# A change to a kernel

A Trainium2 kernel in raw Bass for eight cores. Each change is traced through the code before it is run; then its result is given, and at the end why.

## The inputs

From the reference program:

~~~python
kernel_name = 'mk_seq_postln_d1_jaxref_4096_abcd1f'
def setup_inputs(seed: int = 0):
    np.random.seed(seed)
    _w = jnp.asarray
    def _L0_attn_setup():
        import jax, jax.numpy as jnp
        import numpy as np
        B, T, D = (1, 2048, 4096)
        H, G = (32, 8)
        HD = D // H
        REP = H // G
        KV_DIM = 2 * HD * G
        key = jax.random.key(seed)
        k0, k1, k2, k3 = jax.random.split(key, 4)
        x = jax.random.normal(k0, (B, T, D), dtype=jnp.float32)
        Wq = jax.random.normal(k1, (D, D), dtype=jnp.float32) * 0.02
        Wkv = jax.random.normal(k2, (D, KV_DIM), dtype=jnp.float32) * 0.02
        Wo = jax.random.normal(k3, (D, D), dtype=jnp.float32) * 0.02
        bo = jnp.zeros((D,), dtype=jnp.float32)
        return {'x': x, 'Wq': Wq, 'Wkv': Wkv, 'Wo': Wo, 'bo': bo}
    _L0_attn_in = _L0_attn_setup()
    def _L0_ffn_setup():
        import jax, jax.numpy as jnp
        import numpy as np
        B_, S, D_IN, D_OUT = (4, 2048, 4096, 4096)
        N, RANK, ALPHA = (8, 16, 32)
        SCALE = ALPHA / RANK
        key = jax.random.key(seed)
        kx, ka, kb, kw, kbias = jax.random.split(key, 5)
        x = jax.random.normal(kx, (B_, S, D_IN), dtype=jnp.float32)
        lora_A = jax.random.normal(ka, (N, RANK, D_IN), dtype=jnp.float32) * (1.0 / np.sqrt(D_IN))
        lora_B = jax.random.normal(kb, (N, D_OUT, RANK), dtype=jnp.float32) * (1.0 / np.sqrt(RANK))
        W = jax.random.normal(kw, (D_OUT, D_IN), dtype=jnp.float32) * (1.0 / np.sqrt(D_IN))
        bias = jax.random.normal(kbias, (D_OUT,), dtype=jnp.float32) * 0.01
        lora_weights = jnp.full((N,), 1.0 / N, dtype=jnp.float32)
        return {'x': x, 'lora_A': lora_A, 'lora_B': lora_B, 'W': W, 'bias': bias, 'lora_weights': lora_weights}
    _L0_ffn_in = _L0_ffn_setup()
    _d = {
        "L0_attn_x": _L0_attn_in["x"],
        "L0_attn_Wq": _L0_attn_in["Wq"],
        "L0_attn_Wkv": _L0_attn_in["Wkv"],
        "L0_attn_Wo": _L0_attn_in["Wo"],
        "L0_attn_bo": _L0_attn_in["bo"],
        "L0_ffn_lora_A": _L0_ffn_in["lora_A"],
        "L0_ffn_lora_B": _L0_ffn_in["lora_B"],
        "L0_ffn_W": _L0_ffn_in["W"],
        "L0_ffn_bias": _L0_ffn_in["bias"],
        "L0_ffn_lora_weights": _L0_ffn_in["lora_weights"],
    }
    _x0 = _d["L0_attn_x"]
    _d["L0_attn_x"] = jax.random.normal(jax.random.fold_in(jax.random.key(seed), 1), (4, 2048, 4096), dtype=_x0.dtype)
    del _x0
    return _d
~~~

## The kernel

This version passes the check below.

~~~python
import numpy as np
from contextlib import ExitStack
import concourse.bass as bass
import concourse.mybir as mybir
from concourse.bass_utils import run_bass_kernel_spmd
F32 = mybir.dt.float32
BF16 = mybir.dt.bfloat16
U8 = mybir.dt.uint8
AF = mybir.ActivationFunctionType
ALU = mybir.AluOpType
D = 4096
DC = 32
B = 4
T = 2048
TOK = 1024
H = 32
QTS = 8
NXT = 32
XW = 256
NB = 8
FW = 512
SM_SCALE = 1.0 / float(np.sqrt(128.0))
EPS = 1e-5
MASK_NEG = -1.0e30
LORA_SCALE = 2.0
SCRATCH = 4096
ARENA_BYTES = 223232
OFF_KV = 0
OFF_XM = 65536
OFF_WQ = 131072
OFF_CTX0 = 147456
OFF_S_BIG = (155648, 163840)
OFF_S_SMALL = 172032
OFF_P_BIG = (176128, 180224)
OFF_P_SMALL = (184320, 186368)
OFF_PT_BIG = (188416, 196608)
OFF_PT_SMALL = (203776, 206848)
OFF_MASK = 210944
OFF_SMALL = 212992
OFF_Q = (215040, 219136)
OFF_WKV = 147456
OFF_XT = (65536, 81920, 98304, 114688, 180224, 196608)
OFF_WB = (65536, 98304)
OFF_XCH = (131072, 133120, 135168, 137216)
OFF_BBC = (139264, 141312)
OFF_RST = (143360, 145408)
OFF_ROW = (155648, 172032)
OFF_YROW = (188416, 196608)
OFF_LBT32 = 155648
OFF_HB = 204800
OFF_LAT = 57344
OFF_LBTB = 215040
_CACHED = {}
TILE_ORDER = ([(t, e, jj) for t in range(3) for e in range(2) for jj in range(4)]
              + [(3, 1, jj) for jj in range(4)] + [(3, 0, jj) for jj in range(4)])
FIRST_TILES = (7, 0, 6, 1, 5, 2, 4, 3)
def x_slot(i):
    return (i + 2) % 6
def x_turn(i):
    return sum(1 for k in range(i) if x_slot(k) == x_slot(i))
def task_tile(n):
    return FIRST_TILES[n] if n < 8 else n % 8
def build_nc():
    nc = bass.Bass("TRN2", target_bir_lowering=False, dynamic_dma_scratch_size=SCRATCH)
    d_xs = nc.dram_tensor("xs", [NXT, 128, DC, XW], F32, kind="ExternalInput").ap()
    d_xo = nc.dram_tensor("xo", [QTS, NB, 128, FW], F32, kind="ExternalInput").ap()
    d_wq = nc.dram_tensor("wq", [H, 128, DC, 128], F32, kind="ExternalInput").ap()
    d_wo = nc.dram_tensor("wo", [NB, 128, DC, FW], F32, kind="ExternalInput").ap()
    d_wt = nc.dram_tensor("wt", [NB, 128, DC, FW], F32, kind="ExternalInput").ap()
    d_wkv = nc.dram_tensor("wkv", [128, DC, 512], F32, kind="ExternalInput").ap()
    d_lat = nc.dram_tensor("lat", [128, DC, 128], F32, kind="ExternalInput").ap()
    d_lbt = nc.dram_tensor("lbt", [128, D], F32, kind="ExternalInput").ap()
    d_lw = nc.dram_tensor("lw", [128, 1], F32, kind="ExternalInput").ap()
    d_bo = nc.dram_tensor("bo", [NB, FW], F32, kind="ExternalInput").ap()
    d_bi = nc.dram_tensor("bi", [NB, FW], F32, kind="ExternalInput").ap()
    d_mask = nc.dram_tensor("mask", [128, 384], F32, kind="ExternalInput").ap()
    d_out = nc.dram_tensor("out", [QTS, 128, D], F32, kind="ExternalOutput").ap()
    d_r1 = nc.dram_tensor("r1sc", [QTS, NB, 128, FW], F32, kind="Internal").ap()
    d_r2 = nc.dram_tensor("r2sc", [QTS, NB, 128, FW], F32, kind="Internal").ap()
    arena = nc.alloc_sbuf_tensor("arena", [128, ARENA_BYTES], U8).ap()
    def vbf(off, cols):
        return arena[:, off:off + 2 * cols].bitcast(BF16)
    def vf32(off, cols):
        return arena[:, off:off + 4 * cols].bitcast(F32)
    kv = vbf(OFF_KV, 32768).rearrange("p (g t w c) -> p g t w c", g=2, t=4, w=2)
    wkv = vbf(OFF_WKV, DC * 512)
    xt = [vbf(o, DC * XW) for o in OFF_XT]
    xm = vbf(OFF_XM, 4 * DC * XW).rearrange("p (s k c) -> p s k c", s=4, k=DC)
    wq = [vbf(OFF_WQ + 8192 * s, DC * 128) for s in range(2)]
    s_big = [vf32(o, 2048) for o in OFF_S_BIG]
    s_small = vf32(OFF_S_SMALL, 1024)
    p_big = [vbf(o, 2048) for o in OFF_P_BIG]
    p_small = [vbf(o, 1024) for o in OFF_P_SMALL]
    pt_big = [vbf(OFF_PT_BIG[0], 16 * 256), vbf(OFF_PT_BIG[1], 14 * 256)]
    pt_small = [vbf(OFF_PT_SMALL[0], 6 * 256), vbf(OFF_PT_SMALL[1], 8 * 256)]
    mask = vbf(OFF_MASK, 384)
    qb = [[vbf(OFF_Q[s] + 2048 * i, TOK) for i in range(2)] for s in range(2)]
    ctx0 = vbf(OFF_CTX0, 4 * TOK).rearrange("p (k c) -> p k c", k=4)
    ctxr = vbf(OFF_KV, 28 * TOK).rearrange("p (k c) -> p k c", k=28)
    def ctx(k):
        return ctx0[:, k, :] if k < 4 else ctxr[:, k - 4, :]
    wb = [vbf(o, DC * FW) for o in OFF_WB]
    xch = [vf32(o, FW) for o in OFF_XCH]
    bbc = [vf32(o, FW) for o in OFF_BBC]
    rst = [vf32(o, FW) for o in OFF_RST]
    row = [vf32(o, D) for o in OFF_ROW]
    yrow = [vbf(o, D) for o in OFF_YROW]
    lbt32 = vf32(OFF_LBT32, D)
    hb = vbf(OFF_HB, TOK)
    lat = vbf(OFF_LAT, DC * 128)
    lbtb = vbf(OFF_LBTB, D)
    small = vf32(OFF_SMALL, 512)
    bn = small[:, 0:384].rearrange("p (i b s) -> p i b s", i=QTS, b=NB)
    eps = small[:, 384:385]
    lw = small[:, 385:386]
    mv = small[:, 386:402].rearrange("p (i s) -> p i s", i=QTS)
    sd = small[:, 402:410]
    rstd = small[:, 410:418]
    nmr = small[:, 418:426]
    mx = small[:, 426:434]
    mx1 = small[:, 434:438]
    ls = small[:, 438:446]
    li = small[:, 446:454]
    with ExitStack() as es:
        P = [es.enter_context(nc.psum_tensor(f"P{i}", [128, 1024], F32))[:] for i in range(4)]
        names = (
            [f"x{i}" for i in range(6)] + [f"x0p{i}" for i in range(4)] + [f"wkv{i}" for i in range(4)]
            + ["wq0", "wq1", "mask", "ini", "lat", "lbt", "bbc0", "bbc1"]
            + [f"tr{i}" for i in range(4)]
            + [f"wb{s}{i}" for s in range(2) for i in range(4)]
            + [f"xch{i}" for i in range(4)] + ["rst0", "rst1", "row0", "row1", "r1c0", "r1c1", "yt0", "yt1", "out0", "out1"]
            + ["t_kv", "t_q", "t_s", "t_pv", "t_g", "t_h",
               "a_kv", "a_q", "a_exp", "a_ctx", "a_h", "a_sd", "a_y",
               "v_ini", "v_kv", "v_s", "v_l", "v_p", "v_xb", "v_r", "v_bn", "v_mv", "v_rs", "v_nm", "v_y", "v_lb"]
        )
        S = {n: es.enter_context(nc.semaphore(n)) for n in names}
        def kv_acc(i, a):
            return P[(i % 2) * 2 + a // 2][:, (a % 2) * 512:(a % 2) * 512 + 256]
        def s_ps(n):
            return P[n % 2]
        def q_ps(n):
            return P[2][:, (n % 2) * 512:(n % 2) * 512 + 512]
        PV_BIG = P[3][:, 0:256]
        PV_SMALL = P[3][:, 512:768]
        def step_tiles(d):
            return 7 - d % 4, d % 4
        def pieces(d):
            sb, ss = step_tiles(d)
            big, sml = (2 * sb + 2) * 128, (2 * ss + 2) * 128
            return [(0, sb, 0, 1024, 1), (0, ss, 0, sml, 0), (0, sb, 1024, big - 1024, 1),
                    (1, sb, 0, 1024, 3), (1, ss, 0, sml, 2), (1, sb, 1024, big - 1024, 3)]
        def q_task(n):
            p, r = n // 4, n % 4
            if p == 15:
                return 2 * p + r % 2, r // 2
            return 2 * p + r // 2, r % 2
        def pool_program(g):
            for c in range(4):
                g.dma_start(out=wkv.rearrange("p (k w) -> p k w", k=DC)[:, 8 * c:8 * c + 8, :],
                            in_=d_wkv[:, 8 * c:8 * c + 8, :]).then_inc(S["wkv%d" % c], 16)
                g.dma_start(out=xt[x_slot(0)].rearrange("p (k w) -> p k w", k=DC)[:, 8 * c:8 * c + 8, :],
                            in_=d_xs[0][:, 8 * c:8 * c + 8, :]).then_inc(S["x0p%d" % c], 16)
            for i in range(1, NXT):
                if i >= 6:
                    g.wait_ge(S["t_kv"], 4 * (i - 6) + 4)
                g.dma_start(out=xt[x_slot(i)].rearrange("p (k w) -> p k w", k=DC),
                            in_=d_xs[i]).then_inc(S["x%d" % x_slot(i)], 16)
                if i >= 26 and i < 28:
                    g.dma_start(out=wq[i - 26].rearrange("p (k w) -> p k w", k=DC),
                                in_=d_wq[i - 26]).then_inc(S["wq%d" % (i - 26)], 16)
            g.wait_ge(S["t_kv"], 4 * NXT)
            g.dma_start(out=mask, in_=d_mask).then_inc(S["mask"], 16)
            for h in range(2, H):
                g.wait_ge(S["t_q"], 2 * (h - 2) + 2)
                g.dma_start(out=wq[h % 2].rearrange("p (k w) -> p k w", k=DC),
                            in_=d_wq[h]).then_inc(S["wq%d" % (h % 2)], 16)
            for b in range(2 * NB):
                src = d_wo[b] if b < NB else d_wt[b - NB]
                dst = wb[b % 2].rearrange("p (k w) -> p k w", k=DC)
                if b == 0:
                    g.wait_ge(S["t_q"], 62)
                elif b == 1:
                    g.wait_ge(S["t_q"], 64)
                else:
                    g.wait_ge(S["t_g"], 8 * (b - 1))
                for c in range(4):
                    g.dma_start(out=dst[:, 8 * c:8 * c + 8, :],
                                in_=src[:, 8 * c:8 * c + 8, :]).then_inc(S["wb%d%d" % (b % 2, c)], 16)
                if b == 2:
                    g.wait_ge(S["t_pv"], 128)
                    g.dma_start(out=lat.rearrange("p (k w) -> p k w", k=DC), in_=d_lat).then_inc(S["lat"], 16)
        def pe_program(t):
            for i in range(NXT):
                x = xt[x_slot(i)]
                if i == 0:
                    for c in range(4):
                        t.wait_ge(S["wkv%d" % c], 16)
                        t.wait_ge(S["x0p%d" % c], 16)
                        for a in range(4):
                            for kc in range(8 * c, 8 * c + 8):
                                if a < 2:
                                    mm = t.matmul(kv_acc(i, a), wkv[:, kc * 512 + a * 128:kc * 512 + a * 128 + 128],
                                                  x[:, kc * XW:(kc + 1) * XW], start=(kc == 0), stop=(kc == DC - 1))
                                else:
                                    mm = t.matmul(kv_acc(i, a), x[:, kc * XW + (a - 2) * 128:kc * XW + (a - 1) * 128],
                                                  wkv[:, kc * 512 + 256:kc * 512 + 512], start=(kc == 0), stop=(kc == DC - 1))
                            if c == 3:
                                mm.then_inc(S["t_kv"], 1)
                    continue
                t.wait_ge(S["x%d" % x_slot(i)], 16 * (x_turn(i) + (0 if x_slot(i) == x_slot(0) else 1)))
                for a in range(4):
                    if i >= 2 and a < 2:
                        t.wait_ge(S["a_kv"], 2 * (i - 2) + a + 1)
                    if i >= 2 and a >= 2:
                        t.wait_ge(S["v_kv"], 2 * (i - 2) + a - 1)
                    for kc in range(DC):
                        if a < 2:
                            mm = t.matmul(kv_acc(i, a), wkv[:, kc * 512 + a * 128:kc * 512 + a * 128 + 128],
                                          x[:, kc * XW:(kc + 1) * XW], start=(kc == 0), stop=(kc == DC - 1))
                        else:
                            mm = t.matmul(kv_acc(i, a), x[:, kc * XW + (a - 2) * 128:kc * XW + (a - 1) * 128],
                                          wkv[:, kc * 512 + 256:kc * 512 + 512], start=(kc == 0), stop=(kc == DC - 1))
                    mm.then_inc(S["t_kv"], 1)
            def q_products():
                for n in range(64):
                    h, hf = q_task(n)
                    t.wait_ge(S["wq%d" % (h % 2)], 16 * (h // 2 + 1))
                    if n < 2:
                        t.wait_ge(S["a_kv"], 2 * NXT)
                        t.wait_ge(S["v_kv"], 2 * NXT)
                    else:
                        t.wait_ge(S["a_q"], n - 1)
                    out = q_ps(n).rearrange("p (s c) -> p s c", s=2)
                    for kc in range(DC):
                        mm = t.matmul(out, wq[h % 2][:, kc * 128:(kc + 1) * 128], xm[:, 2 * hf:2 * hf + 2, kc, :],
                                      start=(kc == 0), stop=(kc == DC - 1))
                        if kc == DC - 1:
                            mm.then_inc(S["t_q"], 1)
                        yield
            def g_products(n, k0, k1):
                b, i = n // 8, task_tile(n)
                out = q_ps(n)
                if k0 == 0:
                    if n < 2:
                        t.wait_ge(S["a_q"], 64)
                    else:
                        t.wait_ge(S["v_r"], n - 1)
                for kc in range(k0, k1):
                    if n % 8 == 0 and kc % 8 == 0:
                        t.wait_ge(S["wb%d%d" % (b % 2, kc // 8)], 16 * (b // 2 + 1))
                    if n < 8 and kc == 30:
                        t.wait_ge(S["a_ctx"], 2 * (60 + min(i, 7 - i)) + (1 if i >= 4 else 2))
                    if b == NB and kc == 0:
                        t.wait_ge(S["yt%d" % (i % 2)], 32 * (i // 2 + 1))
                    last = kc == DC - 1 and b < NB
                    mm = t.matmul(out, ctx(kc)[:, i * 128:(i + 1) * 128], wb[b % 2][:, kc * FW:(kc + 1) * FW],
                                  start=(kc == 0), stop=last)
                    if last:
                        mm.then_inc(S["t_g"], 1)
                    yield
                if b >= NB:
                    if n == 8 * NB:
                        t.wait_ge(S["v_lb"], 1)
                        t.wait_ge(S["a_h"], 1)
                    if n == 8 * NB + 4:
                        t.wait_ge(S["a_h"], 2)
                    t.matmul(out, hb[:, i * 128:(i + 1) * 128], lbtb[:, (b - NB) * FW:(b - NB + 1) * FW],
                             start=False, stop=True).then_inc(S["t_g"], 1)
                    yield
            def some(products, n):
                for _ in range(n):
                    next(products)
            def pv(d, small_one):
                p = d // 4
                g = p // 2
                sb, ss = step_tiles(d)
                if small_one:
                    tile, out, pt = ss, PV_SMALL, pt_small[d % 2]
                    t.wait_ge(S["tr0"], 16 * (d + 1))
                    t.wait_ge(S["tr2"], 16 * (d + 1))
                    if d >= 1:
                        t.wait_ge(S["a_ctx"], 2 * (d - 1) + 2)
                else:
                    tile, out, pt = sb, PV_BIG, pt_big[d % 2]
                    t.wait_ge(S["tr1"], 16 * (d + 1))
                    t.wait_ge(S["tr3"], 16 * (d + 1))
                    if d >= 1:
                        t.wait_ge(S["a_ctx"], 2 * (d - 1) + 1)
                for kc in range(2 * tile + 2):
                    mm = t.matmul(out, kv[:, g // 4, g % 4, 1, kc * 128:(kc + 1) * 128], pt[:, kc * 256:(kc + 1) * 256],
                                  start=(kc == 0), stop=(kc == 2 * tile + 1))
                mm.then_inc(S["t_pv"], 1)
            def scores(d, c):
                hh, tile, k0, nk, _ = pieces(d)[c]
                n = 6 * d + c
                p = d // 4
                g = p // 2
                if n < 2:
                    t.wait_ge(S["a_kv"], 2 * NXT)
                    t.wait_ge(S["v_kv"], 2 * NXT)
                else:
                    t.wait_ge(S["v_s"], n - 1)
                if d % 4 == 0 and c == 0:
                    t.wait_ge(S["a_q"], 4 * p + 4)
                for w0 in range(0, nk, 512):
                    w1 = min(nk, w0 + 512)
                    masked = c % 3 != 0 and w1 == nk
                    mm = t.matmul(s_ps(n)[:, w0:w1], qb[p % 2][hh][:, tile * 128:(tile + 1) * 128],
                                  kv[:, g // 4, g % 4, 0, k0 + w0:k0 + w1], start=True, stop=not masked)
                if c % 3 != 0:
                    if n == 1:
                        t.wait_ge(S["mask"], 16)
                    mm = t.matmul(s_ps(n)[:, nk - 256:nk], mask[:, 256:384], mask[:, 0:256], start=False, stop=True)
                mm.then_inc(S["t_s"], 1)
            q = q_products()
            some(q, 128)
            early = [g_products(0, 0, 30), g_products(1, 0, 30), g_products(0, 30, 32), g_products(1, 30, 32)]
            for d in range(64):
                for c in range(6):
                    scores(d, c)
                    if d < 60:
                        some(q, (4, 4, 6, 6, 4, 8)[c])
                    elif d < 62:
                        some(early[d - 60], 5)
                    elif d == 62 and c >= 4:
                        some(early[c - 2], 2)
                    if d >= 2 and c < 2:
                        pv(d - 2, c == 1)
            pv(62, False)
            pv(62, True)
            for n in range(2, 4):
                some(g_products(n, 0, 32), 32)
            pv(63, False)
            pv(63, True)
            for n in range(4, 64):
                some(g_products(n, 0, 32), 32)
            for n in range(64, 128):
                if n in (64, 68):
                    hf = (n - 64) // 4
                    t.wait_ge(S["lat"], 16)
                    t.wait_ge(S["yt0"], 32 * (2 + 2 * hf))
                    t.wait_ge(S["yt1"], 32 * (2 + 2 * hf))
                    for kc in range(DC):
                        mm = t.matmul(P[0][:, hf * 512:hf * 512 + 512], lat[:, kc * 128:(kc + 1) * 128],
                                      ctx(kc)[:, hf * 512:hf * 512 + 512], start=(kc == 0), stop=(kc == DC - 1))
                    mm.then_inc(S["t_h"], 1)
                some(g_products(n, 0, 32), 33)
        def act_program(sc):
            for i in range(NXT):
                t, e, jj = TILE_ORDER[i]
                for a in range(2):
                    sc.wait_ge(S["t_kv"], 4 * i + a + 1)
                    dst = kv[:, a, t, 0, :].rearrange("p (k c) -> p k c", k=16)[:, 4 * jj + e:4 * jj + e + 3:2, :]
                    sc.copy(dst, kv_acc(i, a).rearrange("p (u c) -> p u c", u=2)).then_inc(S["a_kv"], 1)
            def q_out(n):
                h, hf = q_task(n)
                p = h // 2
                sc.wait_ge(S["t_q"], n + 1)
                if n % 4 == 0 and p >= 2:
                    sc.wait_ge(S["t_s"], 24 * (p - 1))
                sc.copy(qb[p % 2][h % 2][:, hf * 512:hf * 512 + 512], q_ps(n)).then_inc(S["a_q"], 1)
            def ctx_out(d, small_one):
                p = d // 4
                sb, ss = step_tiles(d)
                tile, src = (ss, PV_SMALL) if small_one else (sb, PV_BIG)
                sc.wait_ge(S["t_pv"], 2 * d + (2 if small_one else 1))
                k = 2 * p
                both = ctx0[:, k:k + 2, :] if k < 4 else ctxr[:, k - 4:k - 2, :]
                sc.copy(both[:, :, tile * 128:(tile + 1) * 128],
                        src.rearrange("p (u c) -> p u c", u=2)).then_inc(S["a_ctx"], 1)
            def exp_row(d, cls):
                sb, ss = step_tiles(d)
                hh = cls // 2
                last_piece = (1, 2, 4, 5)[cls]
                n = (2 * ss + 2) * 128 if cls % 2 == 0 else (2 * sb + 2) * 128
                src = s_small if cls % 2 == 0 else s_big[hh]
                dst = p_small[hh] if cls % 2 == 0 else p_big[hh]
                col = (d % 2) * 4 + cls
                sc.wait_ge(S["v_s"], 6 * d + last_piece + 1)
                if d >= 1:
                    sc.wait_ge(S["tr%d" % cls], 16 * d)
                sc.activation(dst[:, 0:n], src[:, 0:n], AF.Exp, bias=mx[:, col:col + 1], scale=-1.0,
                              accum_out=ls[:, col:col + 1]).then_inc(S["a_exp"], 1)
            for n in range(4):
                q_out(n)
            for d in range(64):
                if d >= 2:
                    ctx_out(d - 2, False)
                exp_row(d, 0)
                if d >= 2:
                    ctx_out(d - 2, True)
                exp_row(d, 1)
                exp_row(d, 2)
                exp_row(d, 3)
                if d < 60:
                    q_out(4 + d)
            for d in (62, 63):
                ctx_out(d, False)
                ctx_out(d, True)
            for i in range(QTS):
                sc.wait_ge(S["v_mv"], i + 1)
                sc.activation(sd[:, i:i + 1], mv[:, i, 1:2], AF.Sqrt, bias=eps, scale=1.0).then_inc(S["a_sd"], 1)
                sc.wait_ge(S["v_nm"], i + 1)
                if i >= 2:
                    sc.wait_ge(S["yt%d" % (i % 2)], 32 * (i // 2))
                sc.activation(yrow[i % 2][:, 2048:4096], row[i % 2][:, 2048:4096], AF.Identity,
                              bias=nmr[:, i:i + 1], scale=rstd[:, i:i + 1]).then_inc(S["a_y"], 1)
            for hf in range(2):
                sc.wait_ge(S["t_h"], hf + 1)
                sc.copy(hb[:, hf * 512:hf * 512 + 512], P[0][:, hf * 512:hf * 512 + 512]).then_inc(S["a_h"], 1)
            for i in range(QTS):
                sc.wait_ge(S["v_mv"], QTS + i + 1)
                sc.activation(sd[:, i:i + 1], mv[:, i, 1:2], AF.Sqrt, bias=eps, scale=1.0).then_inc(S["a_sd"], 1)
                sc.wait_ge(S["v_nm"], QTS + i + 1)
                sc.activation(row[i % 2][:, 2048:4096], row[i % 2][:, 2048:4096], AF.Identity,
                              bias=nmr[:, i:i + 1], scale=rstd[:, i:i + 1]).then_inc(S["a_y"], 1)
        def dve_program(v):
            v.memset(eps, EPS).then_inc(S["v_ini"], 1)
            for i in range(NXT):
                t, e, jj = TILE_ORDER[i]
                for u in range(2):
                    kc = 2 * (2 * jj + u) + e
                    v.wait_ge(S["t_kv"], 4 * i + 2 + u + 1)
                    v.tensor_copy(kv[:, :, t, 1, kc * 128:(kc + 1) * 128],
                                  kv_acc(i, 2 + u).rearrange("p (g c) -> p g c", g=2)).then_inc(S["v_kv"], 1)
            def shifted(d, c):
                hh, tile, k0, nk, cls = pieces(d)[c]
                n = 6 * d + c
                col = (d % 2) * 4 + cls
                v.wait_ge(S["t_s"], n + 1)
                if cls == 0 and d >= 1:
                    v.wait_ge(S["a_exp"], 4 * (d - 1) + 3)
                if cls == 2:
                    v.wait_ge(S["a_exp"], 4 * d + 1)
                if cls % 2 == 1 and k0 == 0 and d >= 1:
                    v.wait_ge(S["a_exp"], 4 * (d - 1) + cls + 1)
                if cls % 2 == 1 and k0 == 0:
                    v.tensor_scalar(s_big[hh][:, 0:1024], s_ps(n)[:, 0:1024], -SM_SCALE, None, ALU.mult, ALU.min,
                                    accum_out=mx1[:, cls:cls + 1]).then_inc(S["v_s"], 1)
                elif cls % 2 == 1:
                    v.wait_ge(S["v_s"], n - 1)
                    v.tensor_scalar(s_big[hh][:, 1024:1024 + nk], s_ps(n)[:, 0:nk], -SM_SCALE, mx1[:, cls:cls + 1],
                                    ALU.mult, ALU.min, accum_out=mx[:, col:col + 1]).then_inc(S["v_s"], 1)
                else:
                    v.tensor_scalar(s_small[:, 0:nk], s_ps(n)[:, 0:nk], -SM_SCALE, None, ALU.mult, ALU.min,
                                    accum_out=mx[:, col:col + 1]).then_inc(S["v_s"], 1)
            def inverse(d, cls):
                col = (d % 2) * 4 + cls
                v.wait_ge(S["a_exp"], 4 * d + cls + 1)
                v.reciprocal(li[:, col:col + 1], ls[:, col:col + 1]).then_inc(S["v_l"], 1)
            def normed(d, cls):
                sb, ss = step_tiles(d)
                hh = cls // 2
                n = (2 * ss + 2) * 128 if cls % 2 == 0 else (2 * sb + 2) * 128
                p = p_small[hh] if cls % 2 == 0 else p_big[hh]
                col = (d % 2) * 4 + cls
                v.wait_ge(S["v_l"], 4 * d + cls + 1)
                v.tensor_scalar_mul(p[:, 0:n], p[:, 0:n], li[:, col:col + 1]).then_inc(S["v_p"], 1)
            for d in range(64):
                shifted(d, 0)
                if d >= 1:
                    inverse(d - 1, 2)
                shifted(d, 1)
                if d >= 1:
                    normed(d - 1, 2)
                    inverse(d - 1, 3)
                shifted(d, 2)
                if d >= 1:
                    normed(d - 1, 3)
                inverse(d, 0)
                shifted(d, 3)
                normed(d, 0)
                if d == 63:
                    g_out(v, 0)
                shifted(d, 4)
                inverse(d, 1)
                shifted(d, 5)
                normed(d, 1)
                if d == 63:
                    g_out(v, 1)
            inverse(63, 2)
            normed(63, 2)
            inverse(63, 3)
            normed(63, 3)
            for n in range(2, 128):
                if n == 16:
                    v.wait_ge(S["lbt"], 16)
                    v.wait_ge(S["ini"], 16)
                    v.tensor_scalar(lbtb, lbt32, lw, LORA_SCALE, ALU.mult, ALU.mult).then_inc(S["v_lb"], 1)
                g_out(v, n)
                b, i = n // 8, task_tile(n)
                if b % NB == NB - 1:
                    rows_out(v, b // NB, i)
        def g_out(v, n):
            b, i = n // 8, task_tile(n)
            x = xch[n % 4]
            v.wait_ge(S["xch%d" % (n % 4)], 16 * (n // 4 + 1))
            if n % 8 == 0:
                v.wait_ge(S["bbc%d" % (b % 2)], 16 * (b // 2 + 1))
            if b >= NB:
                if n == 8 * NB:
                    v.wait_ge(S["v_rs"], QTS)
                v.tensor_scalar(x, x, mv[:, i, 0:1], rstd[:, i:i + 1],
                                ALU.subtract, ALU.mult).then_inc(S["v_xb"], 1)
                v.wait_ge(S["v_xb"], xb_count(n) - 1)
            v.tensor_tensor(x, x, bbc[b % 2], ALU.add).then_inc(S["v_xb"], 1)
            dst = row[i % 2][:, 3584:4096] if b % NB == NB - 1 else rst[n % 2]
            v.wait_ge(S["t_g"], n + 1)
            if b % NB != NB - 1:
                before = stores_before(n)
                if before:
                    v.wait_ge(S["rst%d" % (n % 2)], 16 * before)
            elif b == NB - 1:
                if i >= 2:
                    v.wait_ge(S["a_y"], i - 1)
                    v.wait_ge(S["r1c%d" % (i % 2)], 16 * (i // 2))
            elif i < 2:
                v.wait_ge(S["a_y"], QTS)
                v.wait_ge(S["r1c%d" % i], 64)
            else:
                v.wait_ge(S["out%d" % (i % 2)], 32 * (i // 2))
            v.wait_ge(S["v_xb"], xb_count(n))
            v.tensor_tensor(dst, q_ps(n), x, ALU.add).then_inc(S["v_r"], 1)
            v.wait_ge(S["v_r"], n + 1)
            v.bn_stats(bn[:, i, b % NB, :], dst).then_inc(S["v_bn"], 1)
        def xb_count(n):
            return n + 1 if n < 64 else 64 + 2 * (n - 63)
        def stores_before(n):
            return sum(1 for k in range(n) if k % 2 == n % 2 and (k // 8) % NB != NB - 1)
        def rows_out(v, ln, i):
            m = QTS * ln + i
            v.wait_ge(S["v_bn"], 64 * ln + 56 + i + 1)
            v.bn_aggr(mv[:, i, :], bn[:, i, :, :]).then_inc(S["v_mv"], 1)
            v.wait_ge(S["a_sd"], m + 1)
            v.reciprocal(rstd[:, i:i + 1], sd[:, i:i + 1]).then_inc(S["v_rs"], 1)
            v.wait_ge(S["v_rs"], m + 1)
            v.wait_ge(S["row%d" % (i % 2)], 16 * (4 * ln + i // 2 + 1))
            v.scalar_tensor_tensor(nmr[:, i:i + 1], mv[:, i, 0:1], -1.0, rstd[:, i:i + 1],
                                   ALU.mult, ALU.mult).then_inc(S["v_nm"], 1)
            dst = row[i % 2] if ln else yrow[i % 2]
            if not ln and i >= 2:
                v.wait_ge(S["yt%d" % (i % 2)], 32 * (i // 2))
            v.tensor_scalar(dst[:, 0:2048], row[i % 2][:, 0:2048], mv[:, i, 0:1], rstd[:, i:i + 1],
                            ALU.subtract, ALU.mult).then_inc(S["v_y"], 1)
        def sp_program(sy):
            sy.dma_start(out=lw, in_=d_lw).then_inc(S["ini"], 16)
            def turned(d, cls):
                sb, ss = step_tiles(d)
                hh = cls // 2
                tile = ss if cls % 2 == 0 else sb
                nk = 2 * tile + 2
                src = p_small[hh] if cls % 2 == 0 else p_big[hh]
                dst = pt_small[d % 2] if cls % 2 == 0 else pt_big[d % 2]
                sy.wait_ge(S["v_p"], 4 * d + cls + 1)
                if d >= 2:
                    sy.wait_ge(S["t_pv"], 2 * (d - 2) + (2 if cls % 2 == 0 else 1))
                out = dst[:, 0:nk * 256].rearrange("p (k u c) -> p k u c", u=2, c=128)[:, :, hh, :]
                sy.dma_start_transpose(out=out, in_=src[:, 0:nk * 128]).then_inc(S["tr%d" % cls], 16)
            def residual(n):
                b, i = n // 8, task_tile(n)
                if n == 0:
                    sy.wait_ge(S["t_q"], 64)
                if n == 64:
                    sy.wait_ge(S["rst0"], 16 * 28)
                    sy.wait_ge(S["rst1"], 16 * 28)
                if n == 120:
                    sy.wait_ge(S["r1c0"], 64)
                    sy.wait_ge(S["r1c1"], 64)
                src = d_xo[i, b] if b < NB else d_r1[i, b - NB]
                sy.dma_start(out=xch[n % 4], in_=src).then_inc(S["xch%d" % (n % 4)], 16)
            def bias(b):
                src = d_bo[b:b + 1, :] if b < NB else d_bi[b - NB:b - NB + 1, :]
                sy.dma_start(out=bbc[b % 2], in_=src.broadcast_to([128, FW])).then_inc(S["bbc%d" % (b % 2)], 16)
            def row_in(ln, i):
                src = d_r2 if ln else d_r1
                sy.dma_start(out=row[i % 2][:, 0:3584].rearrange("p (b c) -> p b c", b=7),
                             in_=src[i, 0:7].rearrange("b p c -> p b c")).then_inc(S["row%d" % (i % 2)], 16)
            for d in range(64):
                if d == 60:
                    for n in range(4):
                        residual(n)
                    bias(0)
                    bias(1)
                for cls in range(4):
                    turned(d, cls)
            sy.wait_ge(S["a_exp"], 256)
            sy.dma_start(out=lbt32, in_=d_lbt).then_inc(S["lbt"], 16)
            for n in range(128):
                b, i = n // 8, task_tile(n)
                ln = b // NB
                sy.wait_ge(S["v_r"], n + 1)
                if b % NB != NB - 1:
                    sy.dma_start(out=(d_r2 if ln else d_r1)[i, b % NB], in_=rst[n % 2]).then_inc(S["rst%d" % (n % 2)], 16)
                elif b == NB - 1:
                    sy.dma_start(out=d_r1[i, b], in_=row[i % 2][:, 3584:4096]).then_inc(S["r1c%d" % (i % 2)], 16)
                if n + 4 < 128:
                    residual(n + 4)
                if n % 8 == 7 and b + 2 < 2 * NB:
                    bias(b + 2)
                if n == 55 or n == 119:
                    sy.wait_ge(S["rst0"], 16 * 28 * (1 + ln))
                    sy.wait_ge(S["rst1"], 16 * 28 * (1 + ln))
                    if ln == 0:
                        sy.wait_ge(S["v_lb"], 1)
                        sy.wait_ge(S["t_pv"], 128)
                    else:
                        sy.wait_ge(S["a_y"], QTS)
                        sy.wait_ge(S["v_y"], QTS)
                    row_in(ln, 0)
                    row_in(ln, 1)
                if b % NB == NB - 1:
                    m = QTS * ln + i
                    sy.wait_ge(S["v_y"], m + 1)
                    if ln == 0:
                        sy.wait_ge(S["a_y"], m + 1)
                        sy.dma_start_transpose(out=ctx0[:, :, i * 128:(i + 1) * 128],
                                               in_=yrow[i % 2][:, 0:512]).then_inc(S["yt%d" % (i % 2)], 16)
                        sy.dma_start_transpose(out=ctxr[:, :, i * 128:(i + 1) * 128],
                                               in_=yrow[i % 2][:, 512:4096]).then_inc(S["yt%d" % (i % 2)], 16)
                    else:
                        sy.dma_start(out=d_out[i][:, 0:2048], in_=row[i % 2][:, 0:2048]).then_inc(S["out%d" % (i % 2)], 16)
                        sy.wait_ge(S["a_y"], m + 1)
                        sy.dma_start(out=d_out[i][:, 2048:4096], in_=row[i % 2][:, 2048:4096]).then_inc(S["out%d" % (i % 2)], 16)
                        if i + 2 < QTS:
                            sy.wait_ge(S["out%d" % (i % 2)], 32 * (i // 2 + 1))
                    if i + 2 < QTS:
                        row_in(ln, i + 2)
            sy.wait_ge(S["out0"], 128)
            sy.wait_ge(S["out1"], 128)
        with nc.Block() as block:
            @block.gpsimd
            def _(g):
                pool_program(g)
            @block.sync
            def _(sy):
                sp_program(sy)
            @block.tensor
            def _(t):
                pe_program(t)
            @block.vector
            def _(v):
                dve_program(v)
            @block.scalar
            def _(sc):
                act_program(sc)
    return nc
def _stage_inputs(L0_attn_x, L0_attn_Wq, L0_attn_Wkv, L0_attn_Wo, L0_attn_bo,
                  L0_ffn_lora_A, L0_ffn_lora_B, L0_ffn_W, L0_ffn_bias,
                  L0_ffn_lora_weights):
    f32 = np.float32
    x = np.asarray(L0_attn_x, f32)
    Wq = np.asarray(L0_attn_Wq, f32)
    Wkv = np.asarray(L0_attn_Wkv, f32)
    Wo = np.asarray(L0_attn_Wo, f32)
    bo = np.asarray(L0_attn_bo, f32)
    lA = np.asarray(L0_ffn_lora_A, f32)
    lB = np.asarray(L0_ffn_lora_B, f32)
    W = np.asarray(L0_ffn_W, f32)
    bi = np.asarray(L0_ffn_bias, f32)
    lw = np.asarray(L0_ffn_lora_weights, f32)
    wt = np.ascontiguousarray(W.T.reshape(DC, 128, NB, FW).transpose(2, 1, 0, 3))
    lat = np.ascontiguousarray(lA.reshape(128, D).T.reshape(DC, 128, 128).transpose(1, 0, 2))
    lbt = np.ascontiguousarray(lB.transpose(0, 2, 1).reshape(128, D))
    lwr = np.ascontiguousarray(np.repeat(lw, 16).reshape(128, 1))
    bo_r = np.ascontiguousarray(bo.reshape(NB, FW))
    bi_r = np.ascontiguousarray(bi.reshape(NB, FW))
    wq_h = Wq.reshape(DC, 128, H, 128).transpose(2, 1, 0, 3)
    wo_h = Wo.reshape(H, 128, D)
    xb = x.reshape(B, 16, 128, DC, 128)
    in_maps = []
    rows_by_core = []
    for c in range(8):
        bq = c // 2
        odd = c % 2
        perm = [b for b in range(B) if b != bq] + [bq]
        order = [gl * 16 + perm[t] * 4 + r for gl in range(2) for t in range(4) for r in range(4)]
        rows = np.concatenate([np.arange(128) + 128 * (2 * s + odd) for s in range(QTS)])
        rows_by_core.append(rows)
        xs = np.empty((NXT, 128, DC, XW), f32)
        for i, (t, e, jj) in enumerate(TILE_ORDER):
            par = odd if e == 0 else 1 - odd
            for u in range(2):
                blk = 2 * (2 * jj + u) + par
                xs[i, :, :, u * 128:(u + 1) * 128] = xb[perm[t], blk].transpose(2, 1, 0)
        if odd == 0:
            wq = np.ascontiguousarray(wq_h[order])
            wo = np.ascontiguousarray(wo_h[order].reshape(DC, 128, NB, FW).transpose(2, 1, 0, 3))
            cols = np.concatenate([np.arange(128) + 512 * bq + 128 * k for k in (0, 2, 1, 3)])
            wkv = np.ascontiguousarray(Wkv[:, cols].reshape(DC, 128, 512).transpose(1, 0, 2))
        xo = np.ascontiguousarray(x[bq][rows].reshape(QTS, 128, NB, FW).transpose(0, 2, 1, 3))
        mask = np.zeros((128, 384), f32)
        mask[:, 0:128] = np.where(np.arange(128)[None, :] <= np.arange(128)[:, None],
                                    np.float32(0.0), np.float32(MASK_NEG))
        mask[:, 128:256] = 0.0 if odd else MASK_NEG
        mask[:, 256:384] = np.eye(128, dtype=f32)
        in_maps.append({
            "xs": xs, "xo": xo, "wq": wq, "wo": wo, "wt": wt, "wkv": wkv,
            "lat": lat, "lbt": lbt, "lw": lwr, "bo": bo_r, "bi": bi_r, "mask": mask,
        })
    return in_maps, rows_by_core
def kernel(**inputs):
    in_maps, rows_by_core = _stage_inputs(**inputs)
    if "nc" not in _CACHED:
        _CACHED["nc"] = build_nc()
    nc = _CACHED["nc"]
    res = run_bass_kernel_spmd(nc, in_maps, core_ids=list(range(8)))
    out = np.empty((B, T, D), np.float32)
    for c in range(8):
        out[c // 2, rows_by_core[c], :] = np.asarray(res.results[c]["out"]).reshape(TOK, D)
    return out
~~~

## The check

Each version is built for the chip and then run in the instruction-level simulator with its race detector on. The run must end, and the outputs must be finite and agree with the reference within bounds. A version can fail by a data race, a semaphore race, a deadlock, NaN or inf, wrong values, a read of memory that it has not written, or a refusal by the build. The simulator fills memory that was never written with NaN and refuses most reads of bytes that still belong to an earlier tile.

## Change 1, to the kernel above

~~~diff
--- before.py
+++ after.py
@@ -127,7 +127,7 @@
             [f"x{i}" for i in range(6)] + [f"x0p{i}" for i in range(4)] + [f"wkv{i}" for i in range(4)]
             + ["wq0", "wq1", "mask", "ini", "lat", "lbt", "bbc0", "bbc1"]
             + [f"tr{i}" for i in range(4)]
-            + [f"wb{s}{i}" for s in range(2) for i in range(4)]
+            + [f"wb{s}{i}" for s in range(2) for i in range(8)]
             + [f"xch{i}" for i in range(4)] + ["rst0", "rst1", "row0", "row1", "r1c0", "r1c1", "yt0", "yt1", "out0", "out1"]
             + ["t_kv", "t_q", "t_s", "t_pv", "t_g", "t_h",
                "a_kv", "a_q", "a_exp", "a_ctx", "a_h", "a_sd", "a_y",
@@ -154,6 +154,10 @@
             if p == 15:
                 return 2 * p + r % 2, r // 2
             return 2 * p + r // 2, r % 2
+        def wq_piece(g, h, c):
+            dst = wq[h % 2].rearrange("p (k w) -> p k w", k=DC)
+            g.dma_start(out=dst[:, 4 * c:4 * c + 4, :],
+                        in_=d_wq[h][:, 4 * c:4 * c + 4, :]).then_inc(S["wq%d" % (h % 2)], 16)
         def pool_program(g):
             for c in range(4):
                 g.dma_start(out=wkv.rearrange("p (k w) -> p k w", k=DC)[:, 8 * c:8 * c + 8, :],
@@ -166,14 +170,16 @@
                 g.dma_start(out=xt[x_slot(i)].rearrange("p (k w) -> p k w", k=DC),
                             in_=d_xs[i]).then_inc(S["x%d" % x_slot(i)], 16)
                 if i >= 26 and i < 28:
-                    g.dma_start(out=wq[i - 26].rearrange("p (k w) -> p k w", k=DC),
-                                in_=d_wq[i - 26]).then_inc(S["wq%d" % (i - 26)], 16)
+                    for c in range(8):
+                        wq_piece(g, i - 26, c)
             g.wait_ge(S["t_kv"], 4 * NXT)
             g.dma_start(out=mask, in_=d_mask).then_inc(S["mask"], 16)
             for h in range(2, H):
                 g.wait_ge(S["t_q"], 2 * (h - 2) + 2)
-                g.dma_start(out=wq[h % 2].rearrange("p (k w) -> p k w", k=DC),
-                            in_=d_wq[h]).then_inc(S["wq%d" % (h % 2)], 16)
+                for c in range(8):
+                    if h >= 4:
+                        g.wait_ge(S["t_s"], 6 * (2 * h - 6) + c)
+                    wq_piece(g, h, c)
             for b in range(2 * NB):
                 src = d_wo[b] if b < NB else d_wt[b - NB]
                 dst = wb[b % 2].rearrange("p (k w) -> p k w", k=DC)
@@ -183,9 +189,14 @@
                     g.wait_ge(S["t_q"], 64)
                 else:
                     g.wait_ge(S["t_g"], 8 * (b - 1))
-                for c in range(4):
-                    g.dma_start(out=dst[:, 8 * c:8 * c + 8, :],
-                                in_=src[:, 8 * c:8 * c + 8, :]).then_inc(S["wb%d%d" % (b % 2, c)], 16)
+                for c in range(8):
+                    if b == 0:
+                        g.wait_ge(S["t_s"], 6 * 59 + 3 * c)
+                    if b == 1 and c == 0:
+                        for cls in range(4):
+                            g.wait_ge(S["tr%d" % cls], 16 * 64)
+                    g.dma_start(out=dst[:, 4 * c:4 * c + 4, :],
+                                in_=src[:, 4 * c:4 * c + 4, :]).then_inc(S["wb%d%d" % (b % 2, c)], 16)
                 if b == 2:
                     g.wait_ge(S["t_pv"], 128)
                     g.dma_start(out=lat.rearrange("p (k w) -> p k w", k=DC), in_=d_lat).then_inc(S["lat"], 16)
@@ -224,7 +235,7 @@
             def q_products():
                 for n in range(64):
                     h, hf = q_task(n)
-                    t.wait_ge(S["wq%d" % (h % 2)], 16 * (h // 2 + 1))
+                    t.wait_ge(S["wq%d" % (h % 2)], 128 * (h // 2 + 1))
                     if n < 2:
                         t.wait_ge(S["a_kv"], 2 * NXT)
                         t.wait_ge(S["v_kv"], 2 * NXT)
@@ -246,8 +257,8 @@
                     else:
                         t.wait_ge(S["v_r"], n - 1)
                 for kc in range(k0, k1):
-                    if n % 8 == 0 and kc % 8 == 0:
-                        t.wait_ge(S["wb%d%d" % (b % 2, kc // 8)], 16 * (b // 2 + 1))
+                    if n % 8 == 0 and kc % 4 == 0:
+                        t.wait_ge(S["wb%d%d" % (b % 2, kc // 4)], 16 * (b // 2 + 1))
                     if n < 8 and kc == 30:
                         t.wait_ge(S["a_ctx"], 2 * (60 + min(i, 7 - i)) + (1 if i >= 4 else 2))
                     if b == NB and kc == 0:
~~~

### Trace

1. The diff, hunk by hunk.
- Names: `range(4)` becomes `range(8)` for `wb{s}{i}`, eight more semaphores.
- `wq_piece` is new: four of the 32 k-chunks of `wq[h % 2]`, +16 on `wq0`/`wq1`.
- The first two heads (at `i` = 26, 27) load as eight pieces each.
- Heads 2..31 load as eight pieces; for `h >= 4` each waits on `t_s >= 6 * (2 * h - 6) + c`.
- `wb` loads go in eight pieces. For `b == 0` each piece waits on `t_s >= 6 * 59 + 3 * c`; for `b == 1` there is one group of waits on `tr0..tr3`.
- PE: the `wq` wait becomes `128 * (h // 2 + 1)`.
- PE: the `wb` waits move to `kc % 4 == 0` and index `kc // 4`.

2. Names. The old list has 14 + 8 + 4 + 8 + 14 + 26 = 74 semaphores, so the new one has 82, below the 256 on the core, of which some are reserved. `wb00..wb07` and `wb10..wb17` exist, and indices `c` and `kc // 4` both run 0..7. That closes the names.

3. `wq_piece`. The destination is `wq[h % 2]` viewed as [128, 32, 128], chunks 4c..4c+3; the source `d_wq[h]` has the same shape. It casts fp32 to bf16 from the GpSimd queue, which is the queue that the Trainium skill requires for a casting DMA. Eight pieces cover chunks 0..31. Eight times 16 is 128 per head, and head h is load number h // 2 on its semaphore, so `128 * (h // 2 + 1)` is exact: head 0 gives 128, head 31 gives 128 * 16 = 2048.

4. Can a partial sum of pieces satisfy that wait wrongly? Pieces of head h+2 are issued only after `t_q >= 2 * h + 2`, which means that the PE has already passed the full count for head h. The only increments in flight on one semaphore therefore belong to one head, and the wait takes the full total. For head 30, products n = 60 and 62 both wait on 2048, and no later load touches that slot. Overwriting is also covered: head 31 waits on `t_q >= 60`, and products 58 and 59 are head 29's last. No fault here.

5. Can the `t_s` waits on heads 4..31 stall the PE? After the first `some(q, 128)` products 0..3 are done. Step d then issues product 4 + d, its first part after `scores(d, 0)`.
- Head 4: product 8 is at d = 4. The last piece needs t_s >= 6 * 2 + 7 = 19, reached by `scores(3, 0)`. Fine.
- Head 17: product 34 is at d = 30. The last piece needs 6 * 28 + 7 = 175 = 6 * 29 + 1, reached at d = 29. Fine.
- Head 30: product 60 is at d = 56; it needs 6 * 54 + 7 = 331, reached by `scores(55, 0)`. Fine.
- Head 31: `q_task(61)` with p = 15, r = 1 gives head 31, half 0, so it is needed at d = 57. The last piece needs 6 * 56 + 7 = 343. `scores(57, 0)` brings the count to 6 * 57 + 1 = 343, and it is issued before product 61 asks for `wq1`. The bound is met with nothing to spare. Its `t_q >= 60` comes from product 59 at d = 55.

6. The `b == 0` block: the Pool queue first waits on `t_q >= 62`, which product 61 meets at d = 57. Then piece c waits on `t_s >= 354 + 3 * c`: 354, 357, 360, 363, 366, 369, 372, 375 for c = 0..7.

Does the PE ask for a piece before its count is reached? The first consumer is `early[0] = g_products(0, 0, 30)`, run by `some(early[d - 60], 5)` at d = 60, five products after each `scores(60, c)`. With n = 0, `n % 8 == 0`, so every fourth kc waits on `wb0(kc // 4)` >= 16. Run by hand, where t_s after `scores(60, k)` is 361 + k:
- k = 0: t_s = 361; kc 0..4, pieces 0 and 1, needing 357. Met.
- k = 1: t_s = 362; kc 5..9, piece 2, needing 360. Met.
- k = 2: t_s = 363; kc 10..14, piece 3 (kc = 12), needing 363. Met exactly.
- k = 3: t_s = 364; kc 15..19, piece 4 (kc = 16), needing 366. Not met.

7. Can the count still reach 366 by another route? `t_s` is incremented only by `mm.then_inc(S["t_s"], 1)` at the end of `scores`, once per call. Counts 365 and 366 come from `scores(60, 4)` and `scores(60, 5)`, which stand after the kc = 16 wait in the PE's own stream. The Trainium skill lets the PE pull weight loads forward but keeps matmuls in program order, and each engine has one instruction stream; the wait holds everything behind it.

Pool is stopped at `g.wait_ge(S["t_s"], 366)` before issuing piece 4, and no other instruction increments `wb04`. So PE waits on `wb04 >= 16`, Pool waits on t_s >= 366, and neither advances. No timing of DMA or other engines alters those counts.

Is the generator count right? Each `next` runs one kc and stops at `yield`; 15 calls over k = 0..2 finish kc 0..14. In k = 3 the second call enters kc = 16. The count stands.

8. Remaining places. The `b == 0` destination, bytes 65536..98303, is `xm` slots 0 and 1, read only by half-0 products; the last are 60 and 61, covered by `t_q >= 62`. No race there before the stop. The `b == 1` waits on `tr` at 1024 = 16 * 64 match 64 transposes per class, but are never reached. Later `wb` loads use `16 * (b // 2 + 1)` per piece semaphore, one increment per block, which agrees.

9. Forecast. Everything up to d = 60 is ordered and the slot-reuse waits hold, so no data or semaphore race is expected first. At d = 60, after the fourth score piece, PE and Pool wait on each other on every schedule: 364 score increments against the 366 that piece 4 demands. The run is expected to stop in a deadlock.

Verdict before the run: it deadlocks (chance of passing: 2 in 100).

### Result

The version deadlocked.

~~~text
DeadlockException: Deadlock detected!
simulate(): machine quiescent with 5 timeline(s) still parked — deadlock:
  Core 0: PL waits for PE, PE waits for PL.
  Core 0: PL is stuck at I-632 (EventSemaphore, just before kernel.py:198): t_s (Sem158) is 364 and must be >= 366. PE I-11148 (Matmult, kernel.py:324) would add 1, but comes 7 instructions after I-11141, where PE is stuck; 19 more instructions would add to it.
  Core 0: PE is stuck at I-11141 (EventSemaphore, just before kernel.py:267): wb04 (Sem130) is 0 and must be >= 16. PL I-633 (DMACopy, kernel.py:198) would add 16, but comes 1 instruction after I-632, where PL is stuck; 7 more instructions would add to it.
  Core 0: DVE is stuck at I-17996 (EventSemaphore, just before kernel.py:456): t_s (Sem158) is 364 and must be >= 365. PE I-11148 (Matmult, kernel.py:324) would add 1, but comes 7 instructions after I-11141, where PE is stuck; 19 more instructions would add to it.
  Core 0: ACT is stuck at I-20656 (EventSemaphore, just before kernel.py:393): v_s (Sem171) is 364 and must be >= 365. DVE I-17998 (TensorScalarPtr, kernel.py:456) would add 1, but comes 2 instructions after I-17996, where DVE is stuck; 19 more instructions would add to it.
  Core 0: SP is stuck at I-1506 (EventSemaphore, just before kernel.py:569): v_p (Sem173) is 241 and must be >= 242. DVE I-18005 (TensorScalarPtr, kernel.py:469) would add 1, but comes 9 instructions after I-17996, where DVE is stuck; 14 more instructions would add to it.
~~~

## Trying a fix

Steps 6 and 7 found it. In the message PL is the Pool queue before piece c = 4, which asks `t_s` for 354 + 12 = 366 and sees 364, and PE is at kc = 16, asking `wb04` for 16 and seeing 0. DVE, ACT and SP only follow.

~~~diff
--- before.py
+++ after.py
@@ -192,5 +192,5 @@
                 for c in range(8):
                     if b == 0:
-                        g.wait_ge(S["t_s"], 6 * 59 + 3 * c)
+                        g.wait_ge(S["t_s"], 6 * 58 + 2 * c)
                     if b == 1 and c == 0:
                         for cls in range(4):
~~~

The eight pieces now ask for 348, 350, up to 362, still spread over the scores. PE first needs pieces 0 and 1 at count 361, and piece 7 at 366, so every count precedes its consumer. Reuse of `xm` stays guarded by `t_q >= 62`. The hidden risk is block 1: its four waits for 1024 depend on transposes that finish before `g_products(8, 0, 32)` and need nothing from that block, so no second cycle is expected. Chance of passing: 93 in 100.

The patched version passed the check.

The pass confirms that the order is free of the cycle, and that the waits on `tr0..tr3` for block 1 complete; the patched version was not run on a chip. It cures the fault. It gives up one count of spacing per piece, and the first wait, 348, adds nothing: `t_q` >= 62 already implies it. `6 * 57 + 3 * c`, ending at 363, would keep the old step of three, though its first three waits, for 342, 345 and 348, would add nothing after `t_q` >= 62; it was not run.

## Why change 1 failed

The deciding rule is from the code: a wait must not need counts that its own signaller issues only after waiting for the result. The passing kernel has the same kind of PE wait. There it was safe because Pool issued the block's pieces after `t_q` >= 62 alone.

A chip would hang too, since each engine has one instruction stream and these semaphore values do not depend on timing; that is not run.

The trace in hindsight. The forecast was right, and by the real cause; step 6 decided it.

Step 7 has one false claim: "no other instruction increments `wb04`". Seven later Pool loads also do, for b = 2, 4, 6, 8, 10, 12 and 14. All come behind the wait at which Pool is parked, so the conclusion stands.

Step 4's "no later load touches that slot" is also false: `xch` occupies the bytes of `wq[0]` (both start at 131072), and SP loads it. `residual(0)` first waits for `t_q` >= 64, after the last product, so no fault follows.

Step 8's "read only by half-0 products" is too narrow: the key and value products read the same bytes as `xt[0]` and `xt[1]`. They stand before the first head product in the PE's stream, so `t_q` >= 62 covers them too.

Recounted and correct: 82 semaphores, the 128 per head, and the head 31 bound of 343 met by `scores(57, 0)`. The failing run reached d = 60, which settles that the head loads do not stall the PE. The later `tr` waits were first reached in the patched version, which passed. The trace named no second fault, and none showed.

To carry over. When a change makes a load wait for a consumer's progress count, run the consumer's instruction order by hand and compare, for every piece up to the last, the count at its first use with the count the load requires.
